# A change to a kernel

A Trainium2 kernel in raw Bass. Each change is traced through the code before it is run; then its result is given, and at the end why.

## The inputs

From the reference program:

~~~python
kernel_name = 'mk_cond_seq_d4_seqx_r2_59be19'
~~~

The reference program's inputs, by name, type and shape:

~~~text
x: float32 [2, 2048, 512]
condB_safetyscore: float32 [2]
condB_theta: float32 [2]
condB_phi: float32 [2]
itok_B_34_63: int32 [2]
fside_Bx16xSxS_0: float32 [2, 16, 2048, 2048]
itok_B_0_7: int32 [2]
mask_Bx1xSxS_bk0: bool [2, 1, 2048, 2048]
L0_cond_U: float32 [512, 32]
L0_cond_V: float32 [512, 32]
L0_cond_safety_bias: float32 [512]
L0_cond_gate_w1: float32 [128, 512]
L0_cond_gate_b1: float32 [128]
L0_cond_gate_w2: float32 [1, 128]
L0_cond_gate_b2: float32 [1]
L0_cond_resp_w: float32 [512, 32]
L0_cond_resp_b: float32 [512]
L2_cond_W_ada: float32 [512, 1024]
L2_cond_b_ada: float32 [1024]
L2_cond_Wq: float32 [512, 512]
L2_cond_bq: float32 [512]
L2_cond_Wk: float32 [512, 512]
L2_cond_bk: float32 [512]
L2_cond_Wv: float32 [512, 512]
L2_cond_bv: float32 [512]
L2_cond_Wo: float32 [512, 512]
L2_cond_bo: float32 [512]
L2_cond_W1: float32 [512, 2048]
L2_cond_b1: float32 [2048]
L2_cond_W2: float32 [2048, 512]
L2_cond_b2: float32 [512]
L2_cond_g2: float32 [512]
L2_cond_beta2: float32 [512]
L3_cond_Wi: float32 [8, 512, 2048]
L3_cond_bi: float32 [8, 2048]
L3_cond_Wo: float32 [8, 2048, 512]
L3_cond_bo: float32 [8, 512]
L3_cond_gamma: float32 [8, 512]
L3_cond_beta: float32 [8, 512]
~~~

## The kernel

This version passes the check below. Parts that the changes do not touch are left out, as marked.

~~~python
from contextlib import ExitStack
import concourse.bass as bass
from concourse import mybir
F32 = mybir.dt.float32
F32R = mybir.dt.float32r
BF16 = mybir.dt.bfloat16
U16 = mybir.dt.uint16
U8 = mybir.dt.uint8
I32 = mybir.dt.int32
ACT = mybir.ActivationFunctionType
ALU = mybir.AluOpType
AX = mybir.AxisListType.X
ds = bass.ds
P = 128
B, S, D = 2, 2048, 512
H, DH = 16, 32
R = 32
FF = 2048
E = 8
TOK = B * S
C = D // P
GT = 4
GTOK = GT * P
NG = TOK // GTOK
GB = NG // B
FC = FF // P
QUARTERS = 4
QF = FF // QUARTERS
PARTS = QF // P
# ... lines 30 to 36 left out
PI = 3.141592653589793
TWO_PI_A, TWO_PI_B, TWO_PI_C = 6.28125, 0.0019350051879882812, 3.019916050561733e-07
ROUND = 12582912.0
MASKED = -1.0e30
LOWEST = -3.0e38
class Link:
    def __init__(self, eng, sem, base=0, per=None, at=None):
        self.eng, self.sem, self.n = eng, sem, 0
        self.start = base if at is None else at * per + base
    def __call__(self, ins):
        self.n += 1
        ins.then_inc(self.sem, 1)
        self.eng.wait_ge(self.sem, self.start + self.n)
def planes(ap):
    return ap.bitcast(BF16).rearrange("p (n two) -> p n two", two=2)
class Core:
    def __init__(self, nc):
        self.nc, self.sems = nc, []
    def sem(self, name):
        self.sems.append(self.nc.alloc_semaphore(name=name))
        return self.sems[-1]
# ... lines 58 to 61 left out
    def sb(self, ctx, name, shape, dt=F32):
        return ctx.enter_context(self.nc.sbuf_tensor(name, shape, dt))
    def ps(self, ctx, name, shape, dt=F32):
        return ctx.enter_context(self.nc.psum_tensor(name, shape, dt))
    def dram(self, name, shape, dt=F32):
        return self.nc.dram_tensor(name, shape, dt, kind="Internal").ap()
def constants(k, i, keep, scr):
    nc = k.nc
    with ExitStack() as ctx:
        sb = lambda *a: k.sb(ctx, *a)
        basis = [keep.basis, sb("basis_odd", [P, C, 2, R])]
        norm2_mask = sb("step_mask", [P, 64])
        resp_w = sb("resp_w", [P, C, R])
        resp_row = sb("resp_row", [33, 512])
        safety_row = sb("safety_row", [33, 512])
        mean_w = sb("mean_w", [P, P])
        ones = sb("ones", [P, P])
        gate_w1 = sb("gate_w1", [P, D])
        gate_b1 = sb("gate_b1", [P, 1])
        gate_w2 = sb("gate_w2", [P, 1])
        gate_b2 = sb("gate_b2", [P, 1])
        score = sb("score", [P, B])
        step_i = sb("step_i", [P, B], I32)
        step_f = sb("step_f", [P, B])
# ... lines 86 to 94 stand in the diff
        shift_a = sb("shift_a", [P, 16])
        sincos = sb("sincos", [P, 16])
        sig = sb("sig", [P, 2 * C])
        z = sb("z", [P, C, B])
        rot_c = sb("rot_c", [P, B, 2, 4])
        nrm = sb("nrm", [P, 2, 2])
        rr = sb("rr", [P, 2])
        prods = sb("prods", [P, C, 2, R])
        dots = sb("dots", [P, 2, R])
        coef = sb("coef", [P, 2, R - 1])
        coef2 = sb("coef2", [P, 2, R - 1])
        outer_p = sb("outer_p", [P, C, 2, R - 1])
        vtv = sb("vtv", [R, R])
        resp_t = sb("resp_t", [R, D])
        a1 = sb("a1", [R, D])
        g33 = sb("g33", [R + 1, D])
        g33s = sb("g33s", [R + 1, D])
        gtmp = sb("gtmp", [R + 1, D])
        eye_s = sb("eye_s", [P, P])
        eye_c = sb("eye_c", [P, P])
        prod = sb("prod", [P, D])
        h1 = sb("h1", [P, B])
        h1r = sb("h1r", [P, B])
# ... lines 118 to 165 stand in the diff
        ]
# ... lines 167 to 373 stand in the diff
def embed(k, i, keep, scr):
    nc = k.nc
    with ExitStack() as ctx:
        sb = lambda *a: k.sb(ctx, *a)
        x_in = sb("x_in", [P, GT, D])
        xt = sb("xt", [P, C, GTOK])
        stats, mv = sb("stats1", [P, 6]), sb("mv1", [P, GT, 2])
# ... lines 381 to 385 left out
        tp = [k.ps(ctx, f"tp{n}", [P, 512]) for n in range(2)]
        hp = [k.ps(ctx, f"hp{n}", [P, 512]) for n in range(2)]
        yp = k.ps(ctx, "yp", [P, 512])
        x1p = [k.ps(ctx, f"x1p{n}", [P, D]) for n in range(3)]
        x_loaded, xt_turned, xt_taken = (k.sem("em_" + n) for n in ("x_loaded", "xt_turned", "xt_taken"))
        y_ready, y_taken, x1_ready, x1_taken = (k.sem("em_" + n) for n in ("y_ready", "y_taken", "x1_ready", "x1_taken"))
        own_idle = k.sem("em_idle")
# ... lines 393 to 398 stand in the diff
        def over_groups(eng, body):
            body(0, 0, None)
            for b in range(B):
                if b:
                    body(b * GB, b, b - 1)
                with eng.Fori(b * GB + 1, (b + 1) * GB) as g:
                    body(g, b, b)
        with nc.Block() as block:
            @block.sync
            def _(sp):
                def load(g):
                    sp.dma_start(x_in[:], tile_of(x_g, g)).then_inc(x_loaded, 16)
# ... lines 411 to 413 left out
                def store_t(g):
                    sp.wait_ge(t32_split, g * C + C + 2)
                    for w, src in enumerate((th, tl)):
                        sp.dma_start(scr.x2t[w].rearrange("(c p) n -> p c n", p=P)[:, :, ds(g * GTOK, GTOK)],
                                     src[:].bitcast(F32)).then_inc(t_stored, 16)
# ... lines 419 to 433 left out
            def _(pool):
                pool.sem_inc(x2_stored, 16)
                def body(g, b, _):
                    for t in range(GT):
                        pool.wait_ge(xn_ready, g * GT + t + 1)
                        if t == 0:
                            pool.wait_ge(x2_stored, g * 16 + 16)
# ... lines 441 to 447 stand in the diff
                def turn_xn(g):
                    pe.wait_ge(xn_ready, g * GT + GT)
                    for c in range(C):
                        pe.wait_ge(t32_ready, g * C + c + 1)
                        for t in range(GT):
                            last = nc.tensor.transpose(hp[c % 2][:, t * P:(t + 1) * P], xn[:, t, c * P:(c + 1) * P], keep.eye[:])
                        last.then_inc(xnt_turned, 1)
                def body(g, b, before):
                    pe.wait_ge(x_loaded, g * 16 + 16)
# ... lines 457 to 482 left out
            def _(act):
                act.sem_inc(xt_taken, 2)
                act.sem_inc(t32_ready, 2)
                act.sem_inc(t32_split, 2)
                def affine(g, b):
                    for c in range(C):
                        act.wait_ge(xnt_turned, g * C + c + 1)
                        act.wait_ge(t32_split, g * C + c + 1)
                        nc.scalar.activation(t32[:, c % 2], hp[c % 2][:], ACT.Identity,
                                             scale=keep.ada[:, c, b:b + 1], bias=keep.ada[:, C + c, b:b + 1]).then_inc(t32_ready, 1)
                def body(g, b, before):
                    if before is not None:
                        act.wait_ge(x1_ready, g * GT)
                    for t in range(GT):
                        act.wait_ge(xt_turned, g * GT + t + 1)
                        nc.scalar.copy(xt[:, :, t * P:(t + 1) * P], tp[t % 2][:].rearrange("p (c n) -> p c n", c=C)).then_inc(xt_taken, 1)
                    if before is not None:
                        affine(g - 1, before)
                    act.wait_ge(y_ready, g + 1)
                    nc.scalar.copy(keep.y33[0:R, :], yp[0:R, :]).then_inc(y_taken, 1)
                    for t in range(GT):
                        act.wait_ge(var_ready, g * GT + t + 1)
                        nc.scalar.activation(std[:, t:t + 1], mv[:, t, 1:2], ACT.Sqrt, bias=keep.eps5[:]).then_inc(std_ready, 1)
# ... lines 506 to 508 left out
            def _(dve):
                dve.sem_inc(x1_taken, 1)
# ... lines 511 to 540 left out
def project(k, i, keep, scr):
    nc = k.nc
    with ExitStack() as ctx:
        sb = lambda *a: k.sb(ctx, *a)
# ... lines 545 to 549 left out
        x_loaded = [k.sem(f"pj_x_loaded{n}") for n in range(2)]
# ... lines 551 to 554 left out
        NJ = 3 * C
# ... lines 556 to 559 left out
        def pair(sp, it, more):
            for n in range(2):
                g = it * 2 + n
                for m in range(2 * C):
                    sp.wait_ge(lo_done, g * 2 * C + m + 1)
                    dst = (scr.q if m < C else scr.k)[:, (m % C) * P:(m % C + 1) * P, ds(g * GTOK, GTOK)]
                    sp.dma_start(dst.rearrange("w f s -> f w s"), parts[m % 2][:].bitcast(F32)).then_inc(qk_stored[m % 2], 16)
                for t in range(GT):
                    sp.wait_ge(v_taken, g * GT + t + 1 + GT)
                    sp.dma_start(scr.v[ds(g * GTOK + t * P, P), :], v_out[t % 2][:]).then_inc(v_stored[t % 2], 16)
                if more:
                    sp.wait_ge(x_used, g + 1)
                    load(sp, g + 2, n)
# ... lines 573 to 648 left out
def attend(k, i, keep, scr):
# ... lines 650 to 655 left out
    GRP = 4
# ... lines 657 to 664 left out
        sb = lambda *a: k.sb(ctx, *a)
# ... lines 666 to 669 left out
        mask = [sb(f"mask{t}", [P, S], BF16) for t in range(2)]
# ... lines 671 to 681 left out
        m_loaded = [k.sem(f"at_m_loaded{t}") for t in range(2)]
# ... lines 683 to 956 left out
        self.nc, self.pool, self.keep, self.n, self.w1, self.w2 = nc, pool, keep, n, w1, w2
# ... lines 958 to 979 left out
        for part in range(PARTS + RAWS):
# ... lines 981 to 994 left out
        sb = lambda *a: k.sb(ctx, *a)
        wo = [sb(f"wo{w}", [P, C, D], F32R) for w in range(2)]
# ... lines 997 to 1010 left out
        own, var_ready, std_ready, xn_ready, xn_turned, h_ready, idle = (
            k.sem("mx_" + n) for n in ("dve_chain", "var_ready", "std_ready", "xn_ready", "xn_turned", "h_ready", "idle"))
        x3_stored, h_stored = k.sem("mx_x3_stored"), [k.sem(f"mx_h_stored{c}") for c in range(C)]
        row = lambda ap: ap.rearrange("(a n) -> a n", a=1)
        loads = [(wo[w][:].bitcast(F32), scr.wo[w].rearrange("(c p) n -> p c n", p=P)) for w in range(2)]
# ... lines 1016 to 1159 left out
def feeds(k, i, keep, scr, out):
    nc = k.nc
    ALL = 2 * NG
    with ExitStack() as ctx:
        sb = lambda n, *a: k.sb(ctx, "ff_" + n, *a)
        sem = lambda n: k.sem("ff_" + n)
# ... lines 1166 to 1171 left out
        sig = [sb(f"sig{n}", [P, GTOK]) for n in range(2)]
# ... lines 1173 to 1181 left out
        res_loaded, res_ready, hid_ready, gate_ready, fp_taken, hid_high, hid_low, second_done = (
            sem(n) for n in ("res_loaded", "res_ready", "hid_ready", "gate_ready", "fp_taken", "hid_high", "hid_low", "second_done"))
        acc_ready, acc_taken, out_ready, out_stored, own, pool_own, var_ready, std_ready, y_ready = (
            sem(n) for n in ("acc_ready", "acc_taken", "out_ready", "out_stored", "dve_chain", "pool_chain", "var_ready", "std_ready", "y_ready"))
# ... lines 1186 to 1191 left out
        def over_groups(eng, body):
            with eng.Fori(0, NG // 2 - 1) as it:
                for n in range(2):
                    body(it * 2 + n, n, False, False)
            body(NG - 2, 0, False, False)
            body(NG - 1, 1, False, True)
            with eng.Fori(0, NG // 2 - 1) as it:
                for n in range(2):
                    body(it * 2 + n + NG, n, True, True)
            body(ALL - 2, 0, True, True)
            body(ALL - 1, 1, True, None)
        with nc.Block() as block:
# ... lines 1204 to 1231 left out
                def body(g, n, ex, more):
                    if more is not None:
                        sp.wait_ge(hid_ready, g * FC + 1)
                        if more:
                            load_xs(g + 1, range(GT))
                        else:
                            load_h(g + 1)
                    if ex and not (isinstance(g, int) and g == NG):
                        store(g - 1, True)
                        load_res(g, True)
                    if not ex:
                        store(g, False)
                        if more is not None:
                            load_res(g + 1, more)
# ... lines 1246 to 1345 left out
                def body(g, n, ex, more):
                    for fc in range(FC):
                        if fc + 2 < FC:
                            first(g, n, ex, fc + 2)
                        elif more is not None:
                            first(g + 1, 1 - n, more, fc + 2 - FC)
                        second(g, ex, fc)
                        if more and fc in TURN_AT:
                            turn(g + 1, fc - TURN_AT[0])
# ... lines 1355 to 1409 left out
            def _(dve):
# ... lines 1411 to 1440 left out
                def moments(g, ts):
                    link = Link(dve, own, base=2 * ts[0], per=2 * GT, at=g - NG)
                    for t in ts:
                        dve.wait_ge(acc_taken, g * GT + GT + t + 1)
                        link(nc.vector.bn_stats(stats[:], res[:, t]))
                        dve.sem_inc(idle_v, 1)
                        link(nc.vector.bn_aggr(mv[:, t], stats[:]))
                    if ts[-1] == GT - 1:
                        dve.sem_inc(var_ready, 1)
                def invert(g):
                    dve.wait_ge(std_ready, g - NG + 1)
                    nc.vector.reciprocal(rstd[:], std[:]).then_inc(r_ready, 1)
                    dve.wait_ge(r_ready, g - NG + 1)
                def normalise(g, t):
                    nc.vector.tensor_scalar(res[:, t], res[:, t], mv[:, t, 0:1], rstd[:, t:t + 1], ALU.subtract, ALU.mult).then_inc(y_ready, 1)
# ... lines 1456 to 1479 left out
                nc.vector.tensor_scalar(gate_b[:], gate_in[:], 1.702, None, ALU.mult).then_inc(set_up, 1)
# ... lines 1481 to 1495 left out
def program(nc, i, out):
    with ExitStack() as outer:
        k = Core(nc)
        scr = Names()
        scr.x2 = k.dram("x2_dram", [TOK, D])
        scr.x2t = k.dram("x2t_dram", [2, D, TOK])
        scr.q = k.dram("q_dram", [2, D, TOK])
        scr.k = k.dram("k_dram", [2, D, TOK])
        scr.v = k.dram("v_dram", [TOK, D])
        scr.mask = k.dram("mask_dram", [TOK, S], BF16)
        scr.ctx_t = k.dram("ctx_dram", [D, TOK])
# ... lines 1507 to 1512 stand in the diff
        keep.eps5 = k.sb(outer, "eps5", [P, 1])
        with ExitStack() as front:
            sb = lambda *a: k.sb(front, *a)
            keep.basis = sb("basis", [P, C, 2, R])
            keep.ada = sb("ada", [P, 2 * C, B])
            keep.ada_row = sb("ada_row", [P, B, 2, D])
            keep.g33 = sb("g33_rot", [R + 1, B, D])
            keep.rot = sb("rot", [P, B, P])
            keep.y33 = sb("y33", [R + 1, GTOK])
            keep.bq, keep.bk, keep.bv = sb("bq", [P, C]), sb("bk", [P, C]), sb("bv", [P, D])
            keep.w_hi = sb("w_hi", [P, 3, C, D], F32R)
            keep.w_lo = sb("w_lo", [P, 3, C, D], F32R)
# ... lines 1525 to 1532 left out
        with ExitStack() as back:
# ... lines 1534 to 1539 left out
            keep.w_high, keep.w_ready = ([nc.alloc_semaphore(name=f"w{n}_{what}") for n in (1, 2)] for what in ("high", "ready"))
# ... lines 1541 to 1568 left out
~~~

## The check

Each version is built for the chip and then run in the instruction-level simulator with its race detector on. The run must end, and the outputs must be finite and agree with the reference within bounds. A version can fail by a data race, a semaphore race, a deadlock, NaN or inf, wrong values, a read of memory that it has not written, or a refusal by the build. The simulator fills memory that was never written with NaN and refuses most reads of bytes that still belong to an earlier tile.

## Change 1, to the kernel above

~~~diff
--- before.py
+++ after.py
@@ -86,9 +86,7 @@
         freq = sb("freq", [P, 2])
         w_ada = sb("w_ada", [P, C, 2 * D])
         b_ada_t = sb("b_ada_t", [P, 2 * C])
-        b_ada_bc = sb("b_ada_bc", [P, 2 * D])
         x_in = sb("x_mean", [P, 2, D])
-        zeros = sb("zeros", [P, D])
         angle = sb("angle", [P, 16])
         turns = sb("turns", [P, 16])
         shift_t = sb("shift_t", [P, 16])
@@ -118,48 +116,44 @@
         base_act = sb("base_act", [P, B])
         mod = sb("mod", [P, B])
         strength = sb("strength", [P, B])
-        wraw = sb("wraw", [P, C, D])
-        wo_part = [sb(f"wo_part{w}", [P, C, D], F32R) for w in range(2)]
         pool_mean = [k.ps(ctx, f"mean_ps{b}", [P, D]) for b in range(B)]
+        norm_ps = k.ps(ctx, "norm_ps", [P, 2, 1])
         coef_ps = [k.ps(ctx, f"coef_ps{n}", [P, 2, R]) for n in range(2)]
-        small_ps = k.ps(ctx, "small_ps", [P, 512])
         ada_ps = k.ps(ctx, "ada_ps", [P, 2 * C, B])
         row_ps = [k.ps(ctx, f"row_ps{n}", [P, 512]) for n in range(2)]
         mask_in = [sb(f"mask_in{n}", [P, S // 4], I32) for n in range(2)]
         mask_bf = [sb(f"mask_bf{n}", [P, S], BF16) for n in range(2)]
         m_loaded, m_stored = ([k.sem(f"{n}{j}") for j in range(2)] for n in ("m_loaded", "m_stored"))
         m_cast = k.sem("m_cast")
-        small_loaded, x_loaded = k.sem("small_loaded"), [k.sem(f"x_loaded{n}") for n in range(2)]
-        eye_ready, eye_wiped = k.sem("eye_ready"), k.sem("eye_wiped")
+        basis_loaded, small_loaded, x_loaded = k.sem("basis_loaded"), k.sem("small_loaded"), [k.sem(f"x_loaded{n}") for n in range(2)]
+        eye_ready, eye_wiped, shifts_set = k.sem("eye_ready"), k.sem("eye_wiped"), k.sem("shifts_set")
         consts_set, mean_tiles, means_ready = k.sem("consts_set"), k.sem("mean_tiles"), k.sem("means_ready")
-        basis_ready, coef_ready, nrm_ready = k.sem("basis_ready"), k.sem("coef_ready"), k.sem("nrm_ready")
+        dots_ready, norm2_ready, coef_ready, nrm_ready = k.sem("dots_ready"), k.sem("norm2_ready"), k.sem("coef_ready"), k.sem("nrm_ready")
         own = k.sem("dve_chain")
         angles_ready, sincos_ready, z_ready = (k.sem(n) for n in ("angles_ready", "sincos_ready", "z_ready"))
         h1_ready, gate_ps_ready, gate_ready = k.sem("h1_ready"), k.sem("gate_ps_ready"), k.sem("gate_ready")
-        ada_ps_ready, row_ready, row_taken = k.sem("ada_ps_ready"), k.sem("row_ready"), k.sem("row_taken")
-        vtv_ready, vtv_taken, respt_ready, respt_taken = (k.sem(n) for n in ("vtv_ready", "vtv_taken", "respt_ready", "respt_taken"))
+        ada_ps_ready, ada_ready, ada_stored, ada_loaded = (k.sem(n) for n in ("ada_ps_ready", "ada_ready", "ada_stored", "ada_loaded"))
+        basis_final, vtv_ready, vtv_taken, respt_ready, respt_taken = (
+            k.sem(n) for n in ("basis_final", "vtv_ready", "vtv_taken", "respt_ready", "respt_taken"))
         a1_ready, a1_taken, g_ready = k.sem("a1_ready"), k.sem("a1_taken"), k.sem("g_ready")
-        w_loaded, w_split, w_low, wo_stored = k.sem("w_loaded"), k.sem("w_split"), k.sem("w_low"), k.sem("wo_stored")
+        TILES = TOK // P
         row = lambda ap: ap.rearrange("(a n) -> a n", a=1)
         bc = lambda ap, n: row(ap).to_broadcast([P, n])
         loads = [
-            (basis[0][:, :, 0, :], i.U.rearrange("(c p) r -> p c r", p=P)),
-            (basis[0][:, :, 1, :], i.V.rearrange("(c p) r -> p c r", p=P)),
+            (step_i[:], bc(i.step, B)),
+            (freq[:], i.freq.rearrange("(c p) -> p c", p=P)),
+            (angle[:, 0:2], bc(i.theta, B)),
+            (angle[:, 2:4], bc(i.phi, B)),
+            (score[:], bc(i.score, B)),
             (resp_w[:], i.resp_w.rearrange("(c p) r -> p c r", p=P)),
             (resp_row[R:R + 1, :], row(i.resp_b)),
             (safety_row[R:R + 1, :], row(i.safety_bias)),
+            (w_ada[:], i.W_ada.rearrange("(c p) n -> p c n", p=P)),
+            (b_ada_t[:], i.b_ada.rearrange("(f p) -> p f", p=P)),
             (gate_w1[:], i.gate_w1),
             (gate_b1[:], i.gate_b1.rearrange("(n a) -> n a", a=1)),
             (gate_w2[:], i.gate_w2.rearrange("a n -> n a")),
             (gate_b2[:], bc(i.gate_b2, 1)),
-            (score[:], bc(i.score, B)),
-            (step_i[:], bc(i.step, B)),
-            (freq[:], i.freq.rearrange("(c p) -> p c", p=P)),
-            (angle[:, 0:2], bc(i.theta, B)),
-            (angle[:, 2:4], bc(i.phi, B)),
-            (w_ada[:], i.W_ada.rearrange("(c p) n -> p c n", p=P)),
-            (b_ada_t[:], i.b_ada.rearrange("(f p) -> p f", p=P)),
-            (b_ada_bc[:], bc(i.b_ada, 2 * D)),
             (keep.bq[:], i.bq.rearrange("(m p) -> p m", p=P)),
             (keep.bk[:], i.bk.rearrange("(m p) -> p m", p=P)),
             (keep.bv[:], bc(i.bv, D)),
@@ -167,207 +161,248 @@
         with nc.Block() as block:
             @block.sync
             def _(sp):
+                x_rows = i.x.rearrange("b s d -> (b s) d")
+                mask_rows = i.mask.rearrange("b a q s -> (b a q) s")
+                def x_load(at):
+                    sp.dma_start(x_in[:, at % 2], x_rows[at * P:(at + 1) * P, :]).then_inc(x_loaded[at % 2], 16)
+                def mask_load(at):
+                    sp.dma_start(mask_in[at % 2][:], mask_rows[at * P:(at + 1) * P, :]).then_inc(m_loaded[at % 2], 16)
+                def mask_store(at):
+                    sp.wait_ge(m_cast, at + 1)
+                    sp.dma_start(scr.mask[at * P:(at + 1) * P, :], mask_bf[at % 2][:]).then_inc(m_stored[at % 2], 16)
+                for w, src in enumerate((i.U, i.V)):
+                    sp.dma_start(basis[0][:, :, w, :], src.rearrange("(c p) r -> p c r", p=P)).then_inc(basis_loaded, 16)
+                for at in range(2):
+                    x_load(at)
+                    mask_load(at)
                 for dst, src in loads:
                     sp.dma_start(dst, src, allow_slow_non_contiguous=True).then_inc(small_loaded, 16)
-                x_rows = i.x.rearrange("b s d -> (b s) d")
-                def x_load(n, at):
-                    sp.dma_start(x_in[:, n], x_rows[ds(at * P, P), :]).then_inc(x_loaded[n], 16)
-                mask_rows = i.mask.rearrange("b a q s -> (b a q) s")
-                def mask_load(n, at):
-                    sp.dma_start(mask_in[n][:], mask_rows[ds(at * P, P), :]).then_inc(m_loaded[n], 16)
-                def mask_store(it, n):
-                    sp.wait_ge(m_cast, it * 2 + n + 1)
-                    sp.dma_start(scr.mask[ds((it * 2 + n) * P, P), :], mask_bf[n][:]).then_inc(m_stored[n], 16)
+                for at in range(TILES):
+                    if at + 2 < TILES:
+                        sp.wait_ge(mean_tiles, at + 1)
+                        x_load(at + 2)
+                    mask_store(at)
+                    if at + 2 < TILES:
+                        mask_load(at + 2)
+                sp.wait_ge(ada_ready, 1)
+                for b in range(B):
+                    sp.dma_start(scr.ada[b].rearrange("(f p) -> p f", p=P), keep.ada[:, :, b], allow_slow_non_contiguous=True).then_inc(ada_stored, 16)
+                sp.wait_ge(ada_stored, 16 * B)
+                for b in range(B):
+                    sp.dma_start(keep.ada_row[:, b].rearrange("p h n -> p (h n)"), bc(scr.ada[b], 2 * D)).then_inc(ada_loaded, 16)
+                sp.wait_ge(ada_loaded, 16 * B)
                 for n in range(2):
-                    x_load(n, n)
-                    mask_load(n, n)
-                with sp.Fori(0, R // 2 - 1) as it:
-                    for n in range(2):
-                        sp.wait_ge(mean_tiles, it * 2 + n + 1)
-                        x_load(n, it * 2 + n + 2)
-                        mask_store(it, n)
-                        mask_load(n, it * 2 + n + 2)
-                for n in range(2):
-                    mask_store(R // 2 - 1, n)
-                for n in range(2):
-                    sp.wait_ge(m_stored[n], 16 + 16 * (R // 2))
+                    sp.wait_ge(m_stored[n], 16 + 16 * (TILES // 2))
             @block.gpsimd
             def _(pool):
                 nc.gpsimd.memset(keep.eye[:], 0.0).then_inc(eye_wiped, 1)
                 pool.wait_ge(eye_wiped, 1)
+                nc.gpsimd.memset(keep.eps5[:], 1e-5).then_inc(shifts_set, 1)
+                pool.wait_ge(shifts_set, 1)
+                nc.gpsimd.memset(keep.y33[R:R + 1, :], 1.0).then_inc(shifts_set, 1)
+                pool.wait_ge(shifts_set, 2)
+                nc.gpsimd.memset(shift_t[:, 0:8], 0.0).then_inc(shifts_set, 1)
+                pool.wait_ge(shifts_set, 3)
+                nc.gpsimd.memset(shift_t[:, 8:16], 0.25).then_inc(shifts_set, 1)
+                pool.wait_ge(shifts_set, 4)
+                nc.gpsimd.memset(shift_a[:, 0:8], 0.0).then_inc(shifts_set, 1)
+                pool.wait_ge(shifts_set, 5)
+                nc.gpsimd.memset(shift_a[:, 8:16], PI / 2).then_inc(shifts_set, 1)
+                pool.wait_ge(shifts_set, 6)
                 nc.gpsimd.affine_select(out=keep.eye[:], in_=keep.eye[:], compare_op=ALU.not_equal, fill=1.0,
                                         base=0, pattern=[[-1, P]], channel_multiplier=1).then_inc(eye_ready, 1)
-                for n, src in enumerate((i.Wq, i.Wk, i.Wv, i.Wo)):
-                    high, low = (keep.w_hi[:, n], keep.w_lo[:, n]) if n < 3 else (wo_part[0][:], wo_part[1][:])
-                    if n:
-                        pool.wait_ge(w_low, n)
-                    pool.dma_start(wraw[:], src.rearrange("(c p) n -> p c n", p=P)).then_inc(w_loaded, 16)
-                    pool.wait_ge(w_loaded, 16 * (n + 1))
-                    nc.gpsimd.tensor_copy(high, wraw[:]).then_inc(w_split, 1)
-                    pool.wait_ge(w_split, n + 1)
-                    nc.gpsimd.tensor_tensor(low, wraw[:], high.bitcast(F32), ALU.subtract).then_inc(w_low, 1)
-                pool.wait_ge(w_low, 4)
-                for w in range(2):
-                    pool.dma_start(scr.wo[w].rearrange("(c p) n -> p c n", p=P), wo_part[w][:].bitcast(F32)).then_inc(wo_stored, 16)
-                pool.wait_ge(wo_stored, 32)
             @block.vector
             def _(dve):
                 link = Link(dve, own)
-                nc.vector.memset(mean_w[:], 1.0 / S).then_inc(consts_set, 1)
-                nc.vector.memset(zeros[:], 0.0).then_inc(consts_set, 1)
+                pair = lambda ap: ap.rearrange("p (n two) -> p n two", two=2)
+                quad = lambda ap: ap.rearrange("p (n four) -> p n four", four=4)
                 nc.vector.memset(ones[:], 1.0).then_inc(consts_set, 1)
                 nc.vector.memset(norm2_mask[:, 0:32], 1.0).then_inc(consts_set, 1)
                 nc.vector.memset(norm2_mask[:, 32:64], 0.0).then_inc(consts_set, 1)
-                nc.vector.memset(keep.eps5[:], 1e-5).then_inc(consts_set, 1)
-                nc.vector.memset(keep.y33[R:R + 1, :], 1.0).then_inc(consts_set, 1)
-                link(nc.vector.memset(shift_t[:, 0:8], 0.0))
-                link(nc.vector.memset(shift_t[:, 8:16], 0.25))
-                link(nc.vector.memset(shift_a[:, 0:8], 0.0))
-                link(nc.vector.memset(shift_a[:, 8:16], PI / 2))
-                dve.wait_ge(consts_set, 7)
-                dve.wait_ge(small_loaded, 16 * len(loads))
-                with dve.Fori(0, R // 2) as it:
-                    for n in range(2):
-                        src, dst = basis[n], basis[1 - n]
-                        chain = Link(dve, own, base=4 + 9 * n, per=18, at=it)
-                        chain(nc.vector.tensor_tensor(prods[:], src[:], src[:, :, :, 0:1].to_broadcast([P, C, 2, R]), ALU.mult))
-                        chain(nc.vector.tensor_tensor(prods[:, 0:2], prods[:, 0:2], prods[:, 2:4], ALU.add))
-                        nc.vector.tensor_tensor(dots[:], prods[:, 0], prods[:, 1], ALU.add).then_inc(basis_ready, 1)
-                        dve.wait_ge(nrm_ready, it * 2 + n + 1)
-                        chain(nc.vector.tensor_scalar(rr[:], nrm[:, n], 1e-8, None, ALU.add))
-                        chain(nc.vector.reciprocal(rr[:], rr[:]))
-                        chain(nc.vector.tensor_tensor(
-                            coef[:], coef_ps[n][:, :, 1:R],
-                            norm2_mask[:, ds(it * 2 + n + 1, R - 1)].unsqueeze(1).to_broadcast([P, 2, R - 1]), ALU.mult))
-                        chain(nc.vector.tensor_tensor(coef2[:], coef[:], rr[:].unsqueeze(2).to_broadcast([P, 2, R - 1]), ALU.mult))
-                        chain(nc.vector.tensor_tensor(dst[:, :, :, R - 1:R], src[:, :, :, 0:1],
-                                                      rr[:].unsqueeze(1).unsqueeze(3).to_broadcast([P, C, 2, 1]), ALU.mult))
-                        chain(nc.vector.tensor_tensor(
-                            outer_p[:], dst[:, :, :, R - 1:R].to_broadcast([P, C, 2, R - 1]),
-                            coef2[:].unsqueeze(1).to_broadcast([P, C, 2, R - 1]), ALU.mult))
-                        chain(nc.vector.tensor_tensor(dst[:, :, :, 0:R - 1], src[:, :, :, 1:R], outer_p[:], ALU.subtract))
-                link = Link(dve, own, base=4 + 9 * R)
-                link(nc.vector.tensor_copy(step_f[:], step_i[:]))
-                link(nc.vector.tensor_scalar(step_f[:], step_f[:], 40.0, None, ALU.mult))
-                for c in range(2):
-                    link(nc.vector.tensor_scalar(angle[:, 4 + 2 * c:6 + 2 * c], step_f[:], freq[:, c:c + 1], None, ALU.mult))
-                link(nc.vector.tensor_copy(angle[:, 8:16], angle[:, 0:8]))
-                link(nc.vector.tensor_scalar(turns[:], angle[:], 1.0 / (2 * PI), None, ALU.mult))
-                link(nc.vector.tensor_tensor(turns[:], turns[:], shift_t[:], ALU.add))
-                link(nc.vector.tensor_scalar(turns[:], turns[:], ROUND, None, ALU.add))
-                link(nc.vector.tensor_scalar(turns[:], turns[:], -ROUND, None, ALU.add))
-                for part in (TWO_PI_A, TWO_PI_B, TWO_PI_C):
-                    link(nc.vector.scalar_tensor_tensor(angle[:], turns[:], -part, angle[:], ALU.mult, ALU.add))
-                link(nc.vector.tensor_tensor(angle[:], angle[:], shift_a[:], ALU.add))
-                nc.vector.tensor_scalar(angle[:], angle[:], 3.1415925, -3.1415925, ALU.min, ALU.max).then_inc(angles_ready, 1)
-                dve.wait_ge(sincos_ready, 3)
-                nc.vector.tensor_tensor(z[:, 0:2].rearrange("p c b -> p (c b)"), sincos[:, 4:8], sig[:, 0:4], ALU.mult).then_inc(z_ready, 1)
-                nc.vector.tensor_tensor(z[:, 2:4].rearrange("p c b -> p (c b)"), sincos[:, 12:16], sig[:, 4:8], ALU.mult).then_inc(z_ready, 1)
-                for col, src, sign in ((0, 0, 1.0), (1, 0, -1.0), (2, 2, 1.0), (3, 2, -1.0)):
-                    link(nc.vector.tensor_copy(rot_c[:, :, 0, col], sincos[:, 8 + src:10 + src]))
-                    link(nc.vector.tensor_scalar(rot_c[:, :, 1, col], sincos[:, src:src + 2], sign, None, ALU.mult))
-                dve.wait_ge(means_ready, B)
-                for b in range(B):
+                nc.vector.memset(mean_w[:], 1.0 / S).then_inc(consts_set, 1)
+                dve.wait_ge(consts_set, 4)
+                dve.wait_ge(basis_loaded, 32)
+                def multiply_angles():
+                    dve.wait_ge(small_loaded, 16 * len(loads))
+                    dve.wait_ge(shifts_set, 6)
+                    link(nc.vector.tensor_copy(step_f[:], step_i[:]))
+                    link(nc.vector.tensor_scalar(step_f[:], step_f[:], 40.0, None, ALU.mult))
+                def place_angles():
+                    for c in range(2):
+                        link(nc.vector.tensor_scalar(angle[:, 4 + 2 * c:6 + 2 * c], step_f[:], freq[:, c:c + 1], None, ALU.mult))
+                def whole_turns():
+                    link(nc.vector.tensor_copy(angle[:, 8:16], angle[:, 0:8]))
+                    link(nc.vector.tensor_scalar(turns[:], angle[:], 1.0 / (2 * PI), None, ALU.mult))
+                    link(nc.vector.tensor_tensor(turns[:], turns[:], shift_t[:], ALU.add))
+                def round_turns():
+                    link(nc.vector.tensor_scalar(turns[:], turns[:], ROUND, None, ALU.add))
+                    link(nc.vector.tensor_scalar(turns[:], turns[:], -ROUND, None, ALU.add))
+                def reduce_angles():
+                    for part in (TWO_PI_A, TWO_PI_B, TWO_PI_C):
+                        link(nc.vector.scalar_tensor_tensor(angle[:], turns[:], -part, angle[:], ALU.mult, ALU.add))
+                def clip_angles():
+                    link(nc.vector.tensor_tensor(angle[:], angle[:], shift_a[:], ALU.add))
+                    nc.vector.tensor_scalar(angle[:], angle[:], 3.1415925, -3.1415925, ALU.min, ALU.max).then_inc(angles_ready, 1)
+                def embed_step():
+                    dve.wait_ge(sincos_ready, 3)
+                    nc.vector.tensor_tensor(z[:, 0:2].rearrange("p c b -> p (c b)"), sincos[:, 4:8], sig[:, 0:4], ALU.mult).then_inc(z_ready, 1)
+                    nc.vector.tensor_tensor(z[:, 2:4].rearrange("p c b -> p (c b)"), sincos[:, 12:16], sig[:, 4:8], ALU.mult).then_inc(z_ready, 1)
+                def rotation(*columns):
+                    for col in columns:
+                        src, sign = 2 * (col // 2), -1.0 if col % 2 else 1.0
+                        link(nc.vector.tensor_copy(rot_c[:, :, 0, col], sincos[:, 8 + src:10 + src]))
+                        link(nc.vector.tensor_scalar(rot_c[:, :, 1, col], sincos[:, src:src + 2], sign, None, ALU.mult))
+                def swap(src, dst):
+                    link(nc.vector.tensor_copy(pair(dst[:])[:, :, 0], pair(src[:])[:, :, 1]))
+                    link(nc.vector.tensor_copy(pair(dst[:])[:, :, 1], pair(src[:])[:, :, 0]))
+                def rotate(src, swapped, tmp, dst, n, b):
+                    m = src.shape[1] // 4
+                    c_of = lambda w: rot_c[0:n, b, w].unsqueeze(1).to_broadcast([n, m, 4])
+                    link(nc.vector.tensor_tensor(quad(tmp[:]), quad(swapped[:]), c_of(1), ALU.mult))
+                    link(nc.vector.tensor_tensor(quad(dst), quad(src[:]), c_of(0), ALU.mult))
+                    link(nc.vector.tensor_tensor(dst, dst, tmp[:], ALU.add))
+                def add_ada():
+                    dve.wait_ge(ada_ps_ready, 1)
+                    link(nc.vector.tensor_tensor(keep.ada[:], ada_ps[:], b_ada_t[:].unsqueeze(2).to_broadcast([P, 2 * C, B]), ALU.add))
+                    nc.vector.tensor_scalar(keep.ada[:, 0:C], keep.ada[:, 0:C], 1.0, None, ALU.add).then_inc(ada_ready, 1)
+                def pooled(b):
+                    dve.wait_ge(means_ready, b + 1)
                     link(nc.vector.tensor_tensor_reduce(out=prod[:], in0=pool_mean[b][:], in1=gate_w1[:], scale=1.0, scalar=0.0,
                                                         op0=ALU.mult, op1=ALU.add, accum_out=h1[:, b:b + 1]))
+                def beside(step):
+                    if step == 6:
+                        multiply_angles()
+                    if step == 7:
+                        place_angles()
+                    if step == 8:
+                        whole_turns()
+                    if step == 9:
+                        round_turns()
+                    if step == 10:
+                        reduce_angles()
+                    if step == 11:
+                        clip_angles()
+                    if step == 15:
+                        embed_step()
+                    if 16 <= step < 20:
+                        rotation(step - 16)
+                    if step == 20:
+                        dve.wait_ge(eye_ready, 1)
+                        swap(keep.eye, eye_s)
+                    if step in (21, 22):
+                        rotate(keep.eye, eye_s, eye_c, keep.rot[:, step - 21], P, step - 21)
+                    if step == 23:
+                        link(nc.vector.tensor_scalar(keep.bq[:], keep.bq[:], DH ** -0.5, None, ALU.mult))
+                    if step == 24:
+                        pooled(0)
+                    if step == 25:
+                        link(nc.vector.tensor_tensor(g33[R:R + 1, :], resp_row[R:R + 1, :], safety_row[R:R + 1, :], ALU.add))
+                    if step == 29:
+                        dve.wait_ge(respt_ready, C)
+                        nc.vector.tensor_copy(resp_t[:], row_ps[0][0:R, :]).then_inc(respt_taken, 1)
+                    if step == 30:
+                        add_ada()
+                for step in range(R):
+                    n = step % 2
+                    src, dst = basis[n], basis[1 - n]
+                    link(nc.vector.tensor_tensor(prods[:], src[:], src[:, :, :, 0:1].to_broadcast([P, C, 2, R]), ALU.mult))
+                    link(nc.vector.tensor_tensor(prods[:, 0:2], prods[:, 0:2], prods[:, 2:4], ALU.add))
+                    nc.vector.tensor_tensor(dots[:], prods[:, 0], prods[:, 1], ALU.add).then_inc(dots_ready, 1)
+                    beside(step)
+                    dve.wait_ge(coef_ready, step + 1)
+                    link(nc.vector.tensor_tensor(
+                        coef[:], coef_ps[n][:, :, 1:R],
+                        norm2_mask[:, step + 1:step + R].unsqueeze(1).to_broadcast([P, 2, R - 1]), ALU.mult))
+                    dve.wait_ge(nrm_ready, step + 1)
+                    link(nc.vector.tensor_scalar(rr[:], nrm[:, n], 1e-8, None, ALU.add))
+                    link(nc.vector.reciprocal(rr[:], rr[:]))
+                    link(nc.vector.tensor_tensor(coef2[:], coef[:], rr[:].unsqueeze(2).to_broadcast([P, 2, R - 1]), ALU.mult))
+                    link(nc.vector.tensor_tensor(dst[:, :, :, R - 1:R], src[:, :, :, 0:1],
+                                                 rr[:].unsqueeze(1).unsqueeze(3).to_broadcast([P, C, 2, 1]), ALU.mult))
+                    link(nc.vector.tensor_tensor(
+                        outer_p[:], dst[:, :, :, R - 1:R].to_broadcast([P, C, 2, R - 1]),
+                        coef2[:].unsqueeze(1).to_broadcast([P, C, 2, R - 1]), ALU.mult))
+                    link(nc.vector.tensor_tensor(dst[:, :, :, 0:R - 1], src[:, :, :, 1:R], outer_p[:], ALU.subtract))
+                dve.sem_inc(basis_final, 1)
+                pooled(1)
                 link(nc.vector.tensor_scalar(h1r[:], h1[:], gate_b1[:], 0.0, ALU.add, ALU.max))
                 nc.vector.tensor_scalar(h1[:], h1r[:], gate_w2[:], None, ALU.mult).then_inc(h1_ready, 1)
+                dve.wait_ge(vtv_ready, 1)
+                nc.vector.tensor_copy(vtv[:], coef_ps[1][0:R, 0, 0:R]).then_inc(vtv_taken, 1)
+                dve.wait_ge(a1_ready, 1)
+                nc.vector.tensor_copy(a1[:], row_ps[1][0:R, :]).then_inc(a1_taken, 1)
                 dve.wait_ge(gate_ready, 2)
                 link(nc.vector.tensor_tensor(strength[:], base_act[:], mod[:], ALU.mult))
-                dve.wait_ge(ada_ps_ready, 1)
-                link(nc.vector.tensor_tensor(keep.ada[:], ada_ps[:], b_ada_t[:].unsqueeze(2).to_broadcast([P, 2 * C, B]), ALU.add))
-                link(nc.vector.tensor_scalar(keep.ada[:, 0:C], keep.ada[:, 0:C], 1.0, None, ALU.add))
-                for b in range(B):
-                    for half in range(2):
-                        n = 2 * b + half
-                        dve.wait_ge(row_ready, n + 1)
-                        nc.vector.scalar_tensor_tensor(keep.ada_row[:, b, half], row_ps[n % 2][:], 1.0 - half,
-                                                       b_ada_bc[:, half * D:(half + 1) * D], ALU.add, ALU.add).then_inc(row_taken, 1)
-                dve.wait_ge(vtv_ready, 1)
-                nc.vector.tensor_copy(vtv[:], small_ps[0:R, 0:R]).then_inc(vtv_taken, 1)
-                dve.wait_ge(respt_ready, C)
-                nc.vector.tensor_copy(resp_t[:], row_ps[0][0:R, :]).then_inc(respt_taken, 1)
-                dve.wait_ge(a1_ready, 1)
-                nc.vector.tensor_copy(a1[:], row_ps[1][0:R, :]).then_inc(a1_taken, 1)
                 dve.wait_ge(g_ready, 1)
                 link(nc.vector.tensor_copy(g33[0:R, :], row_ps[0][0:R, :]))
-                link(nc.vector.tensor_tensor(g33[R:R + 1, :], resp_row[R:R + 1, :], safety_row[R:R + 1, :], ALU.add))
-                dve.wait_ge(eye_ready, 1)
-                pair = lambda ap: ap.rearrange("p (n two) -> p n two", two=2)
-                for src, dst in ((g33, g33s), (keep.eye, eye_s)):
-                    link(nc.vector.tensor_copy(pair(dst[:])[:, :, 0], pair(src[:])[:, :, 1]))
-                    link(nc.vector.tensor_copy(pair(dst[:])[:, :, 1], pair(src[:])[:, :, 0]))
-                quad = lambda ap: ap.rearrange("p (n four) -> p n four", four=4)
+                swap(g33, g33s)
                 for b in range(B):
-                    for src, swapped, tmp, dst, n in ((g33, g33s, gtmp, keep.g33[:, b], R + 1), (keep.eye, eye_s, eye_c, keep.rot[:, b], P)):
-                        m = src.shape[1] // 4
-                        c_of = lambda w: rot_c[0:n, b, w].unsqueeze(1).to_broadcast([n, m, 4])
-                        link(nc.vector.tensor_tensor(quad(tmp[:]), quad(swapped[:]), c_of(1), ALU.mult))
-                        link(nc.vector.tensor_tensor(quad(dst), quad(src[:]), c_of(0), ALU.mult))
-                        link(nc.vector.tensor_tensor(dst, dst, tmp[:], ALU.add))
+                    rotate(g33, g33s, gtmp, keep.g33[:, b], R + 1, b)
                     link(nc.vector.tensor_scalar(keep.g33[:, b], keep.g33[:, b], strength[0:R + 1, b:b + 1], None, ALU.mult))
-                link(nc.vector.tensor_scalar(keep.bq[:], keep.bq[:], DH ** -0.5, None, ALU.mult))
             @block.scalar
             def _(act):
                 for n in range(2):
                     act.sem_inc(m_stored[n], 16)
-                with act.Fori(0, R // 2) as it:
-                    for n in range(2):
-                        act.wait_ge(coef_ready, it * 2 + n + 1)
-                        nc.scalar.activation(nrm[:, n], coef_ps[n][:, :, 0], ACT.Sqrt).then_inc(nrm_ready, 1)
-                        act.wait_ge(m_loaded[n], it * 16 + 16)
-                        act.wait_ge(m_stored[n], it * 16 + 16)
-                        nc.scalar.activation(mask_bf[n][:], mask_in[n][:].bitcast(U8), ACT.Identity, scale=MASKED).then_inc(m_cast, 1)
-                act.wait_ge(angles_ready, 1)
-                nc.scalar.activation(sincos[:], angle[:], ACT.Sin).then_inc(sincos_ready, 1)
-                act.wait_ge(sincos_ready, 1)
-                nc.scalar.activation(sig[:, 0:4], sincos[:, 4:8], ACT.Sigmoid).then_inc(sincos_ready, 1)
-                nc.scalar.activation(sig[:, 4:8], sincos[:, 12:16], ACT.Sigmoid).then_inc(sincos_ready, 1)
-                act.wait_ge(sincos_ready, 3)
-                nc.scalar.activation(mod[:], score[:], ACT.Sigmoid).then_inc(gate_ready, 1)
+                def mask_cast(at):
+                    act.wait_ge(m_loaded[at % 2], (at // 2) * 16 + 16)
+                    act.wait_ge(m_stored[at % 2], (at // 2) * 16 + 16)
+                    nc.scalar.activation(mask_bf[at % 2][:], mask_in[at % 2][:].bitcast(U8), ACT.Identity, scale=MASKED).then_inc(m_cast, 1)
+                casts = 0
+                for step in range(R):
+                    act.wait_ge(norm2_ready, step + 1)
+                    nc.scalar.activation(nrm[:, step % 2], norm_ps[:, :, 0], ACT.Sqrt).then_inc(nrm_ready, 1)
+                    if step == 12:
+                        act.wait_ge(angles_ready, 1)
+                        nc.scalar.activation(sincos[:], angle[:], ACT.Sin).then_inc(sincos_ready, 1)
+                    elif step == 13:
+                        act.wait_ge(sincos_ready, 1)
+                        nc.scalar.activation(sig[:, 0:4], sincos[:, 4:8], ACT.Sigmoid).then_inc(sincos_ready, 1)
+                        nc.scalar.activation(sig[:, 4:8], sincos[:, 12:16], ACT.Sigmoid).then_inc(sincos_ready, 1)
+                        nc.scalar.activation(mod[:], score[:], ACT.Sigmoid).then_inc(gate_ready, 1)
+                    else:
+                        mask_cast(casts)
+                        casts += 1
                 act.wait_ge(gate_ps_ready, 1)
-                nc.scalar.activation(base_act[:], coef_ps[0][:, 0, 0:B], ACT.Sigmoid, bias=gate_b2[:]).then_inc(gate_ready, 1)
+                nc.scalar.activation(base_act[:], norm_ps[:, :, 0], ACT.Sigmoid, bias=gate_b2[:]).then_inc(gate_ready, 1)
+                for at in range(casts, TILES):
+                    mask_cast(at)
             @block.tensor
             def _(pe):
                 mm = nc.tensor.matmul
-                pe.wait_ge(consts_set, 7)
-                pe.wait_ge(small_loaded, 16 * len(loads))
-                steps = R // 2 // B
-                for b in range(B):
-                    mm(pool_mean[b][:], mean_w[:], zeros[:], start=True, stop=False, skip_group_check=True)
-                    with pe.Fori(b * steps, (b + 1) * steps) as it:
-                        for n in range(2):
-                            pe.wait_ge(basis_ready, it * 2 + n + 1)
-                            mm(coef_ps[n][:], ones[:], dots[:], start=True, stop=True).then_inc(coef_ready, 1)
-                            pe.wait_ge(x_loaded[n], it * 16 + 16)
-                            mm(pool_mean[b][:], mean_w[:], x_in[:, n], start=False, stop=False, skip_group_check=True).then_inc(mean_tiles, 1)
-                    mm(pool_mean[b][:], mean_w[:], zeros[:], start=False, stop=True, skip_group_check=True).then_inc(means_ready, 1)
-                pe.wait_ge(z_ready, 2)
-                for f in range(2 * C):
+                def ada_column(f):
                     for c in range(C):
                         last = mm(ada_ps[:, f, :], w_ada[:, c, f * P:(f + 1) * P], z[:, c, :], start=(c == 0), stop=(c == C - 1))
-                last.then_inc(ada_ps_ready, 1)
-                pe.wait_ge(h1_ready, 1)
-                mm(coef_ps[0][:, 0, 0:B], ones[:], h1[:], start=True, stop=True).then_inc(gate_ps_ready, 1)
-                for b in range(B):
-                    for half in range(2):
-                        n = 2 * b + half
-                        if n >= 2:
-                            pe.wait_ge(row_taken, n - 1)
+                    if f == 2 * C - 1:
+                        last.then_inc(ada_ps_ready, 1)
+                pe.wait_ge(consts_set, 4)
+                for step in range(R):
+                    n, b = step % 2, step // (R // B)
+                    pe.wait_ge(dots_ready, step + 1)
+                    mm(norm_ps[:, :, 0], ones[:], dots[:, :, 0], start=True, stop=True).then_inc(norm2_ready, 1)
+                    mm(coef_ps[n][:], ones[:], dots[:], start=True, stop=True).then_inc(coef_ready, 1)
+                    pe.wait_ge(x_loaded[n], (step // 2) * 16 + 16)
+                    ends = step % (R // B) == R // B - 1
+                    mm(pool_mean[b][:], mean_w[:], x_in[:, n], start=(step % (R // B) == 0), stop=ends).then_inc(mean_tiles, 1)
+                    if ends:
+                        pe.wait_ge(mean_tiles, step + 1)
+                        pe.sem_inc(means_ready, 1)
+                    if 18 <= step < 18 + 2 * C:
+                        if step == 18:
+                            pe.wait_ge(z_ready, 2)
+                        ada_column(step - 18)
+                    if step == 27:
+                        pe.wait_ge(eye_ready, 1)
                         for c in range(C):
-                            last = mm(row_ps[n % 2][:], z[:, c, b:b + 1].to_broadcast([P, P]), w_ada[:, c, half * D:(half + 1) * D],
-                                      start=(c == 0), stop=(c == C - 1))
-                        last.then_inc(row_ready, 1)
+                            nc.tensor.transpose(row_ps[0][0:R, c * P:(c + 1) * P], resp_w[:, c, :], keep.eye[:]).then_inc(respt_ready, 1)
+                pe.wait_ge(basis_final, 1)
                 q0 = basis[0]
                 for c in range(C):
-                    last = mm(small_ps[0:R, 0:R], q0[:, c, 1, :], q0[:, c, 1, :], start=(c == 0), stop=(c == C - 1))
+                    last = mm(coef_ps[1][0:R, 0, 0:R], q0[:, c, 1, :], q0[:, c, 1, :], start=(c == 0), stop=(c == C - 1))
                 last.then_inc(vtv_ready, 1)
-                pe.wait_ge(row_taken, 4)
-                pe.wait_ge(eye_ready, 1)
-                for c in range(C):
-                    nc.tensor.transpose(row_ps[0][0:R, c * P:(c + 1) * P], resp_w[:, c, :], keep.eye[:]).then_inc(respt_ready, 1)
                 pe.wait_ge(respt_taken, 1)
                 mm(row_ps[1][0:R, :], q0[0:R, 0, 0, :], resp_t[:], start=True, stop=True).then_inc(a1_ready, 1)
+                pe.wait_ge(h1_ready, 1)
+                mm(norm_ps[:, :, 0], ones[:], h1[:], start=True, stop=True).then_inc(gate_ps_ready, 1)
                 pe.wait_ge(vtv_taken, 1)
                 pe.wait_ge(a1_taken, 1)
                 mm(row_ps[0][0:R, :], vtv[:], a1[:], start=True, stop=True).then_inc(g_ready, 1)
@@ -393,6 +428,9 @@
         var_ready, std_ready, own, xn_ready = (k.sem("em_" + n) for n in ("var_ready", "std_ready", "dve_chain", "xn_ready"))
         xnt_turned, t32_ready, t32_split, t_high = (k.sem("em_" + n) for n in ("xnt_turned", "t32_ready", "t32_split", "t_high"))
         x2_ready, pool_own, x2_stored, t_stored = (k.sem("em_" + n) for n in ("x2_ready", "pool_chain", "x2_stored", "t_stored"))
+        w_loaded, w_split, w_low, wo_stored = (k.sem("em_" + n) for n in ("w_loaded", "w_split", "w_low", "wo_stored"))
+        wraw = sb("wraw", [P, C, D])
+        wo_part = [sb(f"wo_part{w}", [P, C, D], F32R) for w in range(2)]
         x_g = i.x.rearrange("b (g t p) d -> (b g) p t d", t=GT, p=P)
         x2_g = scr.x2.rearrange("(g t p) d -> g p t d", t=GT, p=P)
         tile_of = lambda ap, it: ap[ds(it, 1)].rearrange("a p t d -> p (a t) d")
@@ -441,7 +479,34 @@
                         nc.gpsimd.tensor_tensor(x2[:, t], xn[:, t], keep.ada_row[:, b, 0], ALU.mult).then_inc(pool_own, 1)
                         pool.wait_ge(pool_own, g * GT + t + 1)
                         nc.gpsimd.tensor_tensor(x2[:, t], x2[:, t], keep.ada_row[:, b, 1], ALU.add).then_inc(x2_ready, 1)
-                over_groups(pool, body)
+                def load_weight(n, src):
+                    if n:
+                        pool.wait_ge(w_low, n)
+                    pool.dma_start(wraw[:], src.rearrange("(c p) n -> p c n", p=P)).then_inc(w_loaded, 16)
+                def split_weight(n):
+                    high, low = (keep.w_hi[:, n], keep.w_lo[:, n]) if n < 3 else (wo_part[0][:], wo_part[1][:])
+                    pool.wait_ge(w_loaded, 16 * (n + 1))
+                    nc.gpsimd.tensor_copy(high, wraw[:]).then_inc(w_split, 1)
+                    pool.wait_ge(w_split, n + 1)
+                    nc.gpsimd.tensor_tensor(low, wraw[:], high.bitcast(F32), ALU.subtract).then_inc(w_low, 1)
+                load_weight(0, i.Wq)
+                split_weight(0)
+                load_weight(1, i.Wk)
+                body(0, 0, None)
+                split_weight(1)
+                load_weight(2, i.Wv)
+                with pool.Fori(1, GB) as g:
+                    body(g, 0, 0)
+                split_weight(2)
+                load_weight(3, i.Wo)
+                body(GB, 1, 0)
+                split_weight(3)
+                pool.wait_ge(w_low, 4)
+                for w in range(2):
+                    pool.dma_start(scr.wo[w].rearrange("(c p) n -> p c n", p=P), wo_part[w][:].bitcast(F32)).then_inc(wo_stored, 16)
+                with pool.Fori(GB + 1, NG) as g:
+                    body(g, 1, 1)
+                pool.wait_ge(wo_stored, 32)
             @block.tensor
             def _(pe):
                 mm = nc.tensor.matmul
@@ -1507,6 +1572,7 @@
         scr.x3 = k.dram("x3_dram", [TOK, D])
         scr.x4 = k.dram("x4_dram", [TOK, D])
         scr.ht = k.dram("ht_dram", [D, TOK])
+        scr.ada = k.dram("ada_dram", [B, 2 * D])
         scr.wo = k.dram("wo_parts", [2, D, D])
         keep = Names()
         keep.eye = k.sb(outer, "eye", [P, P])
~~~

### Trace

1. The diff in order.
 - Buffers: `b_ada_bc` and `zeros` go. `wraw` and `wo_part` move to `embed`. PSUM `small_ps` becomes `norm_ps` [P,2,1].
 - Semaphores: `basis_loaded`, `shifts_set`, `dots_ready`, `norm2_ready`, `ada_*` and `basis_final` come in. `row_*` goes, and `w_*` moves.
 - `loads`: U and V are taken out, and the list is reordered.
 - SP: unrolled over 32 tiles, then a round trip of ada through `scr.ada`.
 - Pool: seven memsets in all, then `affine_select`; the weight split goes.
 - DVE: one Python-unrolled loop with `beside(step)`.
 - ACT: unrolled, with Sqrt from `norm_ps` and casts skipped at steps 12 and 13.
 - PE: unrolled, with a separate norm matmul and the small matmuls interleaved.
 - `embed`: 24 KiB per partition added, and the pool weight splits go between groups.
 - `program`: `scr.ada` [2,1024].

2. Do removed names leave readers? `zeros` fed only the opening and closing matmuls, now replaced by `start=(step % (R // B) == 0), stop=ends`. `small_ps` fed vtv, now `coef_ps[1][0:R, 0, 0:R]`. `b_ada_bc` fed the `ada_row` arithmetic, now DMA. No printed reader is left.

3. PSUM. Tensors: 2 pool_mean, norm, 2 coef, ada, 2 row, which is eight, as before. Could `norm_ps` and `coef_ps` share a bank, where ACT would read the norm while PE writes coef? Packed tightly, the old `row_ps` would start at 4096+512+2048+64 = 6720 and cross the bank edge at 8192, and its 512-column matmuls could not be legal. So tight byte packing is excluded; eight tensors fit eight banks at one bank each. The exact allocator rule is not printed, so this keeps a small residue.

4. DVE/PE/ACT loop, step 0. DVE forms `dots` and raises dots_ready=1. PE writes `norm_ps` (norm2_ready=1), then `coef_ps[0]` (coef_ready=1). ACT writes `nrm[:,0]` (nrm_ready=1). DVE waits for both and updates `basis[1]`. At step 1 PE rewrites the single `norm_ps` only after dots_ready 2, which follows `dve.wait_ge(nrm_ready, 1)`, so ACT's read has ended. `dots` is rewritten after coef_ready 1, the later of the two matmuls reading it. `prods` is rewritten after the same wait, which implies the dots instruction finished. Step 31 writes `basis[0]`, the buffer read as `q0`. Every basis write is linked before `dve.sem_inc(basis_final, 1)`.

5. Mask slices: `norm2_mask[:, step + 1:step + R]` at step 31 is 32:63, 31 columns, all zero. At step 0 it is 1:32, all ones. Four memsets match `consts_set` 4.

6. Who now waits for the small loads? PE no longer does, yet reads `w_ada` at step 18 and `resp_w` at 27. DVE waits `16 * len(loads)` in `multiply_angles` at step 6. Its later dots_ready and z_ready increments carry that to PE. ACT reads `score` at step 13, after angles_ready. `gate_b2` comes later still, and `bq` at DVE step 23. The basis has `basis_loaded` 32. All are covered through the chain.

7. Can the interleaving deadlock? DVE step 11 clips; ACT at 12 runs Sin and at 13 the sigmoids, bringing sincos_ready to 3. DVE asks for 3 at step 15, after ACT's step 13 needed only dots_ready 14. PE step 18 asks for z_ready 2, from DVE step 15. PE step 27 transposes and DVE asks for respt_ready 4 at step 29. The last ada column is PE step 25 (18+7), and DVE asks at 30. Each producer lies ahead.

8. SP against ACT casts. PE step s needs x tile s, issued in SP trip s-2, after `mask_store(s-3)`, so m_cast s-2. For s=15 that is cast 12, which ACT makes at step 14, needing only norm2_ready 15 from PE step 14. For s=14 it is cast 11, made at ACT step 11. For s=31 it is cast 28, at ACT step 30. Cast 12 waits m_stored[0] for 6*16+16=112: the seed and six stores, 0 to 10. Casts 30 and 31 follow `gate_ps_ready`, which needs h1, hence means_ready 2, and not those casts. No cycle appears.

9. DMA semaphores with shared counts. `x_loaded[n]`: trip at+2 is issued after mean_tiles at+1, whose matmul waited for the previous load, so one is in flight per semaphore. `m_loaded` and `m_stored` behave alike through m_cast. `basis_loaded`, `small_loaded`, `ada_stored` and `ada_loaded` are only waited on at their full totals.

10. Means. PE opens pool_mean[0] at step 0 with start and closes it at 15. Other matmuls in between go to other tensors, whose `first_mm` clears only their own bank. Tiles 16–31 go to pool_mean[1]. `pe.wait_ge(mean_tiles, 16)` precedes `pe.sem_inc(means_ready, 1)`, so completion backs the increment. DVE reads bank 0 at step 24 while PE writes the other bank.

11. Ada values. `add_ada` links the bias add, then adds 1 to columns 0:C with the ada_ready increment. The store maps feature f*128+p, and the load fills `ada_row[:, b]` as h then n. Half 0 is scale+1 and half 1 is shift, like the old `1.0 - half`. The store's wait of 32 precedes the DRAM read, as the Trainium skill demands for a DMA reading an earlier DMA's bytes. Within each column of `ada_ps`, four matmuls complete before the next start, so clearing bits costs nothing.

12. Tail. PE vtv into `coef_ps[1]` follows basis_final. a1 needs `resp_t`, respt_taken 1 from DVE step 29. The gate matmul into `norm_ps` follows h1_ready, hence every Sqrt. DVE takes vtv, then a1, then waits gate_ready 2 (mod and base_act). The last matmul waits for both copies and overwrites `row_ps[0]`, already taken. PE order vtv, a1, gate, g agrees with DVE order.

13. Pool constants: six shifts_set increments, each followed by a wait, and DVE waits 6. `y33` row 32 and `eps5` are written before the block ends. The rotation columns give src 0,0,2,2 and signs +,-,+,-, as before. `swap` of the identity waits eye_ready. The g33 row R is written at step 25, before `swap(g33, g33s)`.

14. Embed pool. GB=4, NG=8. Group order is 0, Fori 1–3, 4, Fori 5–7, with the same b values as `over_groups`. Weights: load n waits w_low n, and split n waits w_loaded 16(n+1), so `wraw` is never overwritten while read. The low part waits w_split. `wo_part` is stored after w_low 4, and `wo_stored` 32 is awaited at the end. Would anything in embed read `w_hi` sooner? The printed embed lines use xn, ada, ada_row, y33; the x1 matmul operands are left out. The SBUF total for embed is not formable either; the printed residents are near 67 KiB plus 24 KiB, with working tiles of a few 8 KiB blocks, well under 208 KiB as far as shown.

15. Weighing. No printed place yields a fault. The riskiest new access is PE rewriting the single `norm_ps`, closed by `dve.wait_ge(nrm_ready, step + 1)` before the next `dots`. Residual doubt lies with the bank placement of `norm_ps` and unseen embed lines. A pass is forecast.

Verdict before the run: it passes the check (chance of passing: 87 in 100).

### Result

The version passed the check. It also gave the right result on a Trainium2 chip.

## Why change 1 passed

A near version failed with a data race:

~~~text
RaceCondition: Serialization hazard (Pool instruction with Q7 core 2 writing SBUF partitions 32-47 then Pool instruction with Q7 core 0 writing SBUF partitions 32-47): the earlier instruction is Pool instruction #6 and engine Pool is only synchronized with Pool instructions through #4 when the current instruction issues; two Q7 cores both reading, or both writing, the same 16 SBUF partitions at the same time can corrupt data and hang the Pool engine (seen on trn2 hardware). Make the Pool engine wait for the earlier instruction's completion before it issues the current one.
Earlier instruction:
[cut]
~~~

From that version to this one:

~~~diff
--- before.py
+++ after.py
@@ -197,11 +197,17 @@
             def _(pool):
                 nc.gpsimd.memset(keep.eye[:], 0.0).then_inc(eye_wiped, 1)
+                pool.wait_ge(eye_wiped, 1)
                 nc.gpsimd.memset(keep.eps5[:], 1e-5).then_inc(shifts_set, 1)
+                pool.wait_ge(shifts_set, 1)
                 nc.gpsimd.memset(keep.y33[R:R + 1, :], 1.0).then_inc(shifts_set, 1)
+                pool.wait_ge(shifts_set, 2)
                 nc.gpsimd.memset(shift_t[:, 0:8], 0.0).then_inc(shifts_set, 1)
+                pool.wait_ge(shifts_set, 3)
                 nc.gpsimd.memset(shift_t[:, 8:16], 0.25).then_inc(shifts_set, 1)
+                pool.wait_ge(shifts_set, 4)
                 nc.gpsimd.memset(shift_a[:, 0:8], 0.0).then_inc(shifts_set, 1)
+                pool.wait_ge(shifts_set, 5)
                 nc.gpsimd.memset(shift_a[:, 8:16], PI / 2).then_inc(shifts_set, 1)
-                pool.wait_ge(eye_wiped, 1)
+                pool.wait_ge(shifts_set, 6)
                 nc.gpsimd.affine_select(out=keep.eye[:], in_=keep.eye[:], compare_op=ALU.not_equal, fill=1.0,
                                         base=0, pattern=[[-1, P]], channel_multiplier=1).then_inc(eye_ready, 1)
~~~

The place most easily broken is Pool's new run of memsets, which the earlier kernel issued for these constants on the vector engine. `keep.eps5` spans all 128 partitions, so its core 2 writes partitions 32-47. `keep.y33[R:R + 1, :]` starts at partition 32 (R = 32), and cores are counted from the operand's start, so core 0 writes it. The next memset, `shift_t[:, 0:8]`, starts at 0 again and gives 32-47 back to core 2.

The near version had no wait between these memsets. Its message reports core 2 and then core 0 writing partitions 32-47. That order likely means `eps5` followed by `y33`, though the printed part of the message names no tensor. `pool.wait_ge(shifts_set, 1)` closes that pair, and `pool.wait_ge(shifts_set, 2)` closes the reverse pair, `y33` then `shift_t` (that pair alone: not run).

The deciding rule comes from the message: Pool must wait for the earlier instruction when two Q7 cores would write the same 16 partitions, even in different tensors. The GPSIMD page supports it in part: consecutive Pool instructions are no barrier between cores, though its stated case is a read of another core's writes.

`pool.wait_ge(shifts_set, 6)` also carries the order on to `affine_select`.

The trace in hindsight. The forecast was right. Step 13 came nearest to the deciding place: it counted "six shifts_set increments, each followed by a wait". It did not say why the waits matter, since it never noticed that `y33`'s start at partition 32 shifts the core map. Step 15 ranked the `norm_ps` rewrite as riskiest; steps 4 and 12 close that soundly through `nrm_ready` and `h1_ready`.

Recounting gives 6720 in step 3, cast 12 at ACT step 14 and the value 112 in step 8, and GB=4, NG=8 in step 14.

Step 3 rested on an unprinted allocator, and step 14 on left-out embed lines and a partial space sum. The pass settles both doubts for this build: the banks and the space sufficed.

To carry over. When constants are moved onto Pool, list each instruction's start partition and work out which Q7 core touches each group of 16. Where the start changes between neighbours, look for a completion wait between them, even if they write different tensors.
